# Attention stage: pair all probability blocks for the softmax sums, split each sum into two column pieces, and delay the copy and normalise steps

A Trainium2 kernel in raw Bass, reviewed for correctness before it was run.

## The reference

~~~python
import numpy as np
import jax
import jax.numpy as jnp
def _softmax(x, axis=-1):
    return jax.nn.softmax(x, axis=axis)
def _gelu(x):
    return jax.nn.gelu(x, approximate=True)
def _silu(x):
    return jax.nn.silu(x)
def _sigmoid(x):
    return jax.nn.sigmoid(x)
def _layernorm(x, axis=-1, eps=1e-05):
    m = jnp.mean(x, axis=axis, keepdims=True)
    v = jnp.var(x, axis=axis, keepdims=True)
    return (x - m) / jnp.sqrt(v + eps)
def _scatter_add(tgt, idx, src, axis=0):
    return tgt.at[idx].add(src)
def _segment_sum(src, seg, n):
    return jax.ops.segment_sum(src, seg, n)
kernel_name = 'mk_xattn_seq_d1_seqx_r2_6139e0'
def setup_inputs(seed: int=0):
    np.random.seed(seed)
    _w = jnp.asarray
    def _rec_inputs():
        import jax
        import jax.numpy as jnp
        _rk = jax.random.key(seed)
        x = -0.0002928 + 1 * jax.random.normal(jax.random.fold_in(_rk, 1), (4, 1024, 512), jnp.float32)
        _lenS = 1024 - jax.random.randint(jax.random.fold_in(_rk, 7), (4,), 0, max(1, 1024 // 4) + 1, jnp.int32)
        _lenS2 = 1024 - jax.random.randint(jax.random.fold_in(_rk, 8), (4,), 0, max(1, 1024 // 4) + 1, jnp.int32)
        _ctx_1024P = jax.random.normal(jax.random.fold_in(_rk, 11), (4, 16, 512), jnp.float32)
        _ctx_1024c = jax.random.dirichlet(jax.random.fold_in(_rk, 511), 0.3 * jnp.ones((16,), jnp.float32), (4, 1024))
        _ctx_1024t = jnp.einsum('bsk,bkd->bsd', _ctx_1024c, _ctx_1024P)
        _ctx_1024t = _ctx_1024t * jax.lax.rsqrt(jnp.mean(jnp.square(_ctx_1024t)) + 1e-12) * 0.953939
        ctx_1024 = -0.000514642 + 1.00011 * (_ctx_1024t + 0.3 * jax.random.normal(jax.random.fold_in(_rk, 611), (4, 1024, 512), jnp.float32))
        return (x, ctx_1024)
    x, ctx_1024 = _rec_inputs()
    def _L0_xattn_setup():
        import jax, jax.numpy as jnp
        import numpy as np
        D_MODEL = 512
        N_HEADS = 16
        D_FF = 2048
        BLOCK = 64
        ROUTER_H = 128
        NEG = -1000000000.0
        def _layernorm(x, g, b, eps=1e-05):
            mu = x.mean(-1, keepdims=True)
            var = ((x - mu) ** 2).mean(-1, keepdims=True)
            return (x - mu) * jax.lax.rsqrt(var + eps) * g + b
        def _block_sparse_self_attn(x, qkv_w, sa_out_w, sa_out_b, r_w1, r_b1, r_w2, r_b2):
            B, S, D = x.shape
            H, Dh = (N_HEADS, D // N_HEADS)
            nb = S // BLOCK
            qkv = x @ qkv_w.T
            q, k, v = jnp.split(qkv, 3, axis=-1)
            q = q.reshape(B, S, H, Dh).transpose(0, 2, 1, 3)
            kh = k.reshape(B, S, H, Dh).transpose(0, 2, 1, 3)
            vh = v.reshape(B, S, H, Dh).transpose(0, 2, 1, 3)
            scores = jnp.einsum('bhqd,bhkd->bhqk', q, kh) / jnp.sqrt(jnp.float32(D))
            block_repr = k.reshape(B, nb, BLOCK, D).mean(axis=2)
            r = jax.nn.relu(block_repr @ r_w1.T + r_b1) @ r_w2.T + r_b2
            keep0 = jax.nn.sigmoid(r[0, :, 0]) > 0.5
            allowed = keep0[:, None] & keep0[None, :]
            allowed_pos = jnp.repeat(jnp.repeat(allowed, BLOCK, 0), BLOCK, 1)
            scores = jnp.where(allowed_pos[None, None], scores, NEG)
            causal = jnp.triu(jnp.ones((S, S), bool), k=1)
            scores = jnp.where(causal[None, None], -jnp.inf, scores)
            p = jax.nn.softmax(scores, axis=-1)
            out = jnp.einsum('bhqk,bhkd->bhqd', p, vh)
            out = out.transpose(0, 2, 1, 3).reshape(B, S, D)
            return out @ sa_out_w.T + sa_out_b
        def _mha_cross(q_in, kv_in, in_w, in_b, out_w, out_b):
            B, S, D = q_in.shape
            M = kv_in.shape[1]
            H, Dh = (N_HEADS, D // N_HEADS)
            wq, wk, wv = jnp.split(in_w, 3, axis=0)
            bq, bk, bv = jnp.split(in_b, 3, axis=0)
            q = (q_in @ wq.T + bq).reshape(B, S, H, Dh).transpose(0, 2, 1, 3)
            k = (kv_in @ wk.T + bk).reshape(B, M, H, Dh).transpose(0, 2, 1, 3)
            v = (kv_in @ wv.T + bv).reshape(B, M, H, Dh).transpose(0, 2, 1, 3)
            scores = jnp.einsum('bhqd,bhkd->bhqk', q, k) / jnp.sqrt(jnp.float32(Dh))
            p = jax.nn.softmax(scores, axis=-1)
            out = jnp.einsum('bhqk,bhkd->bhqd', p, v).transpose(0, 2, 1, 3).reshape(B, S, D)
            return out @ out_w.T + out_b
        key = jax.random.key(seed)
        ks = jax.random.split(key, 24)
        B, S, M, D = (2, 1024, 512, D_MODEL)
        s = lambda k, shape, fan: jax.random.normal(k, shape, jnp.float32) * (1.0 / np.sqrt(fan))
        return {'tgt': jax.random.normal(ks[0], (B, S, D), jnp.float32), 'memory': jax.random.normal(ks[1], (B, M, D), jnp.float32), 'qkv_w': s(ks[2], (3 * D, D), D), 'sa_out_w': s(ks[3], (D, D), D), 'sa_out_b': jnp.zeros((D,), jnp.float32), 'r_w1': s(ks[4], (ROUTER_H, D), D), 'r_b1': jnp.zeros((ROUTER_H,), jnp.float32), 'r_w2': s(ks[5], (1, ROUTER_H), ROUTER_H), 'r_b2': jnp.zeros((1,), jnp.float32), 'ca_in_w': s(ks[6], (3 * D, D), D), 'ca_in_b': jnp.zeros((3 * D,), jnp.float32), 'ca_out_w': s(ks[7], (D, D), D), 'ca_out_b': jnp.zeros((D,), jnp.float32), 'ff_w1': s(ks[8], (D_FF, D), D), 'ff_b1': jnp.zeros((D_FF,), jnp.float32), 'ff_w2': s(ks[9], (D, D_FF), D_FF), 'ff_b2': jnp.zeros((D,), jnp.float32), 'n1_g': jnp.ones((D,), jnp.float32), 'n1_b': jnp.zeros((D,), jnp.float32), 'n2_g': jnp.ones((D,), jnp.float32), 'n2_b': jnp.zeros((D,), jnp.float32), 'n3_g': jnp.ones((D,), jnp.float32), 'n3_b': jnp.zeros((D,), jnp.float32)}
    _L0_xattn_all = _L0_xattn_setup()
    _L0_xattn_in = {k: v for k, v in _L0_xattn_all.items() if k in ('qkv_w', 'sa_out_w', 'sa_out_b', 'r_w1', 'r_b1', 'r_w2', 'r_b2', 'ca_in_w', 'ca_in_b', 'ca_out_w', 'ca_out_b', 'ff_w1', 'ff_b1', 'ff_w2', 'ff_b2', 'n1_g', 'n1_b', 'n2_g', 'n2_b', 'n3_g', 'n3_b')}
    del _L0_xattn_all
    return {'x': x, 'ctx_1024': ctx_1024, 'L0_xattn_qkv_w': _L0_xattn_in['qkv_w'], 'L0_xattn_sa_out_w': _L0_xattn_in['sa_out_w'], 'L0_xattn_sa_out_b': _L0_xattn_in['sa_out_b'], 'L0_xattn_r_w1': _L0_xattn_in['r_w1'], 'L0_xattn_r_b1': _L0_xattn_in['r_b1'], 'L0_xattn_r_w2': _L0_xattn_in['r_w2'], 'L0_xattn_r_b2': _L0_xattn_in['r_b2'], 'L0_xattn_ca_in_w': _L0_xattn_in['ca_in_w'], 'L0_xattn_ca_in_b': _L0_xattn_in['ca_in_b'], 'L0_xattn_ca_out_w': _L0_xattn_in['ca_out_w'], 'L0_xattn_ca_out_b': _L0_xattn_in['ca_out_b'], 'L0_xattn_ff_w1': _L0_xattn_in['ff_w1'], 'L0_xattn_ff_b1': _L0_xattn_in['ff_b1'], 'L0_xattn_ff_w2': _L0_xattn_in['ff_w2'], 'L0_xattn_ff_b2': _L0_xattn_in['ff_b2'], 'L0_xattn_n1_g': _L0_xattn_in['n1_g'], 'L0_xattn_n1_b': _L0_xattn_in['n1_b'], 'L0_xattn_n2_g': _L0_xattn_in['n2_g'], 'L0_xattn_n2_b': _L0_xattn_in['n2_b'], 'L0_xattn_n3_g': _L0_xattn_in['n3_g'], 'L0_xattn_n3_b': _L0_xattn_in['n3_b']}
def reference(x, ctx_1024, L0_xattn_qkv_w, L0_xattn_sa_out_w, L0_xattn_sa_out_b, L0_xattn_r_w1, L0_xattn_r_b1, L0_xattn_r_w2, L0_xattn_r_b2, L0_xattn_ca_in_w, L0_xattn_ca_in_b, L0_xattn_ca_out_w, L0_xattn_ca_out_b, L0_xattn_ff_w1, L0_xattn_ff_b1, L0_xattn_ff_w2, L0_xattn_ff_b2, L0_xattn_n1_g, L0_xattn_n1_b, L0_xattn_n2_g, L0_xattn_n2_b, L0_xattn_n3_g, L0_xattn_n3_b):
    import jax
    import jax.numpy as jnp
    def _L0_xattn_ref(tgt, memory, qkv_w, sa_out_w, sa_out_b, r_w1, r_b1, r_w2, r_b2, ca_in_w, ca_in_b, ca_out_w, ca_out_b, ff_w1, ff_b1, ff_w2, ff_b2, n1_g, n1_b, n2_g, n2_b, n3_g, n3_b):
        import jax, jax.numpy as jnp
        import numpy as np
        D_MODEL = 512
        N_HEADS = 16
        D_FF = 2048
        BLOCK = 64
        ROUTER_H = 128
        NEG = -1000000000.0
        def _layernorm(x, g, b, eps=1e-05):
            mu = x.mean(-1, keepdims=True)
            var = ((x - mu) ** 2).mean(-1, keepdims=True)
            return (x - mu) * jax.lax.rsqrt(var + eps) * g + b
        def _block_sparse_self_attn(x, qkv_w, sa_out_w, sa_out_b, r_w1, r_b1, r_w2, r_b2):
            B, S, D = x.shape
            H, Dh = (N_HEADS, D // N_HEADS)
            nb = S // BLOCK
            qkv = x @ qkv_w.T
            q, k, v = jnp.split(qkv, 3, axis=-1)
            q = q.reshape(B, S, H, Dh).transpose(0, 2, 1, 3)
            kh = k.reshape(B, S, H, Dh).transpose(0, 2, 1, 3)
            vh = v.reshape(B, S, H, Dh).transpose(0, 2, 1, 3)
            scores = jnp.einsum('bhqd,bhkd->bhqk', q, kh) / jnp.sqrt(jnp.float32(D))
            block_repr = k.reshape(B, nb, BLOCK, D).mean(axis=2)
            r = jax.nn.relu(block_repr @ r_w1.T + r_b1) @ r_w2.T + r_b2
            keep0 = jax.nn.sigmoid(r[0, :, 0]) > 0.5
            allowed = keep0[:, None] & keep0[None, :]
            allowed_pos = jnp.repeat(jnp.repeat(allowed, BLOCK, 0), BLOCK, 1)
            scores = jnp.where(allowed_pos[None, None], scores, NEG)
            causal = jnp.triu(jnp.ones((S, S), bool), k=1)
            scores = jnp.where(causal[None, None], -jnp.inf, scores)
            p = jax.nn.softmax(scores, axis=-1)
            out = jnp.einsum('bhqk,bhkd->bhqd', p, vh)
            out = out.transpose(0, 2, 1, 3).reshape(B, S, D)
            return out @ sa_out_w.T + sa_out_b
        def _mha_cross(q_in, kv_in, in_w, in_b, out_w, out_b):
            B, S, D = q_in.shape
            M = kv_in.shape[1]
            H, Dh = (N_HEADS, D // N_HEADS)
            wq, wk, wv = jnp.split(in_w, 3, axis=0)
            bq, bk, bv = jnp.split(in_b, 3, axis=0)
            q = (q_in @ wq.T + bq).reshape(B, S, H, Dh).transpose(0, 2, 1, 3)
            k = (kv_in @ wk.T + bk).reshape(B, M, H, Dh).transpose(0, 2, 1, 3)
            v = (kv_in @ wv.T + bv).reshape(B, M, H, Dh).transpose(0, 2, 1, 3)
            scores = jnp.einsum('bhqd,bhkd->bhqk', q, k) / jnp.sqrt(jnp.float32(Dh))
            p = jax.nn.softmax(scores, axis=-1)
            out = jnp.einsum('bhqk,bhkd->bhqd', p, v).transpose(0, 2, 1, 3).reshape(B, S, D)
            return out @ out_w.T + out_b
        x = _layernorm(tgt, n1_g, n1_b)
        tgt = tgt + _block_sparse_self_attn(x, qkv_w, sa_out_w, sa_out_b, r_w1, r_b1, r_w2, r_b2)
        x = _layernorm(tgt, n2_g, n2_b)
        tgt = tgt + _mha_cross(x, memory, ca_in_w, ca_in_b, ca_out_w, ca_out_b)
        x = _layernorm(tgt, n3_g, n3_b)
        ff = jax.nn.relu(x @ ff_w1.T + ff_b1) @ ff_w2.T + ff_b2
        return tgt + ff
    x = _L0_xattn_ref(x, ctx_1024, L0_xattn_qkv_w, L0_xattn_sa_out_w, L0_xattn_sa_out_b, L0_xattn_r_w1, L0_xattn_r_b1, L0_xattn_r_w2, L0_xattn_r_b2, L0_xattn_ca_in_w, L0_xattn_ca_in_b, L0_xattn_ca_out_w, L0_xattn_ca_out_b, L0_xattn_ff_w1, L0_xattn_ff_b1, L0_xattn_ff_w2, L0_xattn_ff_b2, L0_xattn_n1_g, L0_xattn_n1_b, L0_xattn_n2_g, L0_xattn_n2_b, L0_xattn_n3_g, L0_xattn_n3_b)
    return x
_drawn_inputs = setup_inputs
def setup_inputs(seed=0):
    import zlib
    import numpy as np
    out = dict(_drawn_inputs(seed))
    spreads = {'L0_xattn_sa_out_b': (0.0, 0.1),
     'L0_xattn_r_b1': (0.0, 0.8),
     'L0_xattn_ca_in_b': (0.0, 0.1),
     'L0_xattn_ca_out_b': (0.0, 0.1),
     'L0_xattn_ff_b1': (0.0, 0.1),
     'L0_xattn_ff_b2': (0.0, 0.1),
     'L0_xattn_n1_g': (1.0, 0.6),
     'L0_xattn_n1_b': (0.0, 0.1),
     'L0_xattn_n2_g': (1.0, 0.2),
     'L0_xattn_n2_b': (0.0, 0.464),
     'L0_xattn_n3_g': (1.0, 0.2),
     'L0_xattn_n3_b': (0.0, 0.1)}
    factors = {'L0_xattn_r_w1': 2.759, 'L0_xattn_r_w2': 5.697}
    for name, (base, spread) in spreads.items():
        noise = np.random.default_rng([zlib.crc32(name.encode()), seed]).standard_normal(out[name].shape)
        drawn = base * np.exp(spread * noise) if base else spread * noise
        out[name] = jnp.asarray(drawn.astype(out[name].dtype))
    for name, factor in factors.items():
        out[name] = (out[name] * factor).astype(out[name].dtype)
    return out
~~~

## The kernel before

This version passed the check below.

Parts that the change does not touch are left out, as marked.

~~~python
from contextlib import ExitStack
import concourse.bass as bass
from concourse import mybir
ALU = mybir.AluOpType
ACT = mybir.ActivationFunctionType
AX = mybir.AxisListType
F32 = mybir.dt.float32
F32R = mybir.dt.float32r
BF16 = mybir.dt.bfloat16
P = 128
B, S, D = 4, 1024, 512
H, DH = 16, 32
HG = P // DH
NG = H // HG
FF = 2048
BLOCK = 64
NBLK = S // BLOCK
TOK = 512
SUB = TOK // P
HALVES = S // TOK
TILES = B * HALVES
KC = D // P
KT = S // P
NEG = -1.0e9
CAUSAL = -1.0e30
EPS = 1e-5
AUG = 3 * DH
MASK_ROW, MAX_HI_ROW, MAX_LO_ROW = AUG, AUG + 1, AUG + 2
ROWS = AUG + 3
# ... lines 30 to 43 left out
class Semaphores:
    def __init__(self, nc, ctx, tag):
        self.nc, self.ctx, self.tag, self.all = nc, ctx, tag, []
    def __call__(self, name):
        self.all.append(self.ctx.enter_context(self.nc.semaphore(self.tag + name)))
        return self.all[-1]
    def clear(self):
        numbers = sorted(s.num for s in self.all)
        starts = [n for n in numbers if n - 1 not in numbers]
        with self.nc.Block() as block:
            @block.sync
            def _(sp):
                for start in starts:
# ... lines 57 to 59 left out
                    sp.sem_clear(range(start, end))
def three(pe, out, pairs, start, stop):
    last = None
    for n, (wh, wl, xh, xl) in enumerate(pairs):
# ... lines 64 to 67 left out
def router_stage(nc, keep, x_tiles, ln_g, ln_b, wk, r_w1, r_b1, r_w2, r_b2):
    with ExitStack() as ctx:
        sb = lambda name, shape, dt=F32: ctx.enter_context(nc.sbuf_tensor("r_" + name, shape, dt))
# ... lines 71 to 90 left out
        ps = ctx.enter_context(nc.psum_tensor("r_ps", [P, 4, 512], F32))
# ... lines 92 to 96 left out
        with nc.Block() as block:
# ... lines 98 to 119 left out
            def _(dve):
                dve.wait_ge(loaded_x, 16 * HALVES)
                for t in range(KT):
                    last = dve.bn_stats(stats[:, t, :], x[:, t, :])
# ... lines 124 to 155 left out
            def _(pe):
# ... lines 157 to 176 left out
                pe.wait_ge(relu_done, 1)
                pe.matmul(ps[:, 3, 0:NBLK], w2_all[:], hidden[:], start=True, stop=True).then_inc(logits, 1)
        sem.clear()
def projection_stage(nc, tag, ident, src, mix=None, norm=None, weights=(), chans=(), toks=None,
                     keep_xt=None):
    RING = 4
# ... lines 183 to 196 left out
    with ExitStack() as ctx:
        sb = lambda name, shape, dt=F32: ctx.enter_context(nc.sbuf_tensor(tag + name, shape, dt))
# ... lines 199 to 207 left out
        tr = ctx.enter_context(nc.psum_tensor(tag + "tr", [P, 2, TOK], F32))
        ring = ctx.enter_context(nc.psum_tensor(tag + "ring", [P, RING, 512], F32))
# ... lines 210 to 261 left out
        with nc.Block() as block:
# ... lines 263 to 365 left out
            def _(act):
                if small:
                    act.wait_ge(small_loaded, 16 * len(small))
                def prepare(numbers):
                    for u in numbers:
                        act.wait_ge(raw_loaded[u % 4], 16 * (u // 4 + 1))
                        act.copy(pieces[u][1], raw[:, u % 4, :]).then_inc(w_hi_done, 1)
                def split(i, b, s):
                    act.wait_ge(o_loaded, (i + 1) * 16)
                    if at_least(i, 1):
                        act.wait_ge(filled, mix_seq(i - 1, SUB - 1) + 1)
                    for c in range(KC):
                        act.copy(o_hi[:, c, :], o[:, c, :]).then_inc(o_hi_done, 1)
                def mixing(i, b, s):
                    pass
                def turning(i, b, s):
                    for c in range(KC):
# ... lines 383 to 388 left out
                        else:
                            act.copy(xt[:, c, :], tr[:, c % 2, :]).then_inc(turned_out, 1)
                def working(i, b, s, half):
                    for kind, k in halves[half]:
                        if kind == "chan":
                            uses = i * (n_chan // 4) + k // 4
                            act.wait_ge(emptied, work_seq(i, k) + 1)
                            if k >= 4 or at_least(i, 1):
                                act.wait_ge(hi_stored[k % 4], uses * 16)
                                act.wait_ge(lo_ready, i * n_chan + k - 3)
                            act.copy(part_hi[:, k % 4, :], full[:, k % 4, :]).then_inc(hi_ready, 1)
                schedule(act, prepare, split, mixing, turning, working)
            @block.gpsimd
            def _(pool):
# ... lines 403 to 405 left out
                if small:
                    pool.wait_ge(small_loaded, 16 * len(small))
                def prepare(numbers):
                    for u in numbers:
# ... lines 410 to 427 left out
                def turning(i, b, s):
                    for c in range(KC):
# ... lines 430 to 432 left out
                        pool.tensor_tensor(x_lo[:, s, c, :], xt[:, c, :], x_hi[:, s, c, :].bitcast(F32),
                                           ALU.subtract).then_inc(x_lo_done, 1)
                def working(i, b, s, half):
                    for kind, k in halves[half]:
                        if kind == "chan":
# ... lines 438 to 445 left out
            def _(dve):
# ... lines 447 to 476 left out
                def turning(i, b, s):
                    for c in range(KC):
                        dve.wait_ge(turned_out, i * KC + c + 1)
                        if c == 0 and at_least(i, 2):
                            if work:
                                dve.wait_ge(filled, work_seq(i - 2, len(work) - 1) + 1)
                            if keep_xt:
                                dve.wait_ge(xt_stored[s], b * 32)
                            dve.wait_ge(x_lo_done, (i - 1) * KC)
                        dve.tensor_copy(x_hi[:, s, c, :], xt[:, c, :]).then_inc(x_hi_done, 1)
                def working(i, b, s, half):
                    for n, (kind, k) in enumerate(halves[half]):
                        q = half * len(halves[0]) + n
# ... lines 490 to 495 left out
                        else:
                            if k == 0 and at_least(i, 2):
                                dve.wait_ge(tok_stored[s], b * 16 * NG)
                            if k == 0 and isinstance(i, int) and i == 0 and small:
                                dve.wait_ge(small_loaded, 16 * len(small))
                            out = tok_out[:, s, k, :]
                            ins = (dve.tensor_tensor(out, bank, tok_bias[:], ALU.add) if toks[1] is not None
# ... lines 503 to 506 left out
            def _(pe):
# ... lines 508 to 514 left out
                def mixing(i, b, s):
# ... lines 516 to 520 left out
                    for u in range(SUB):
                        bank_free(mix_seq(i, u), u, i)
                        cols = slice(u * P, (u + 1) * P)
                        three(pe, ring[:, u % RING, :],
                                     [(o_hi[:, c, cols], o_lo[:, c, cols], ow_hi[:, c, :], ow_lo[:, c, :])
                                      for c in range(KC)], True, True).then_inc(filled, 1)
                def turning(i, b, s):
                    if norm:
# ... lines 529 to 532 left out
                    for c in range(KC):
# ... lines 534 to 538 left out
                        last.then_inc(turned, 1)
                def working(i, b, s, half):
                    if not work:
                        return
                    if half == 0:
                        pe.wait_ge(x_lo_done, (i + 1) * KC)
                    for n, (kind, k) in enumerate(halves[half]):
                        q = half * len(halves[0]) + n
                        bank_free(work_seq(i, q), q, i)
                        if isinstance(i, int) and i == 0:
                            used = chans[k][0] // KC if kind == "chan" else toks[0]
                            pe.wait_ge(w_lo_done, n_mix_pieces + (used + 1) * KC)
                        bank = ring[:, q % RING, :]
                        if kind == "chan":
                            w, m = divmod(chans[k][0], KC)
                            cols = slice(m * P, (m + 1) * P)
                            pairs = [(w_hi[:, w, c, cols], w_lo[:, w, c, cols], x_hi[:, s, c, :], x_lo[:, s, c, :])
                                     for c in range(KC)]
                        else:
                            cols = slice(k * P, (k + 1) * P)
                            pairs = [(x_hi[:, s, c, cols], x_lo[:, s, c, cols], w_hi[:, toks[0], c, :],
                                      w_lo[:, toks[0], c, :]) for c in range(KC)]
                        three(pe, bank, pairs, True, True).then_inc(filled, 1)
                schedule(pe, prepare, split, mixing, turning, working)
        sem.clear()
def attention_stage(nc, tag, ident, q_hi, q_lo, k_hi, k_lo, v, out, keep=None, mask_qk=None,
                    mask_kq=None, ident_bf=None):
    causal = keep is not None
    N = B * NG
    SETS = 3
    steps = [(h, t, max(0, t * P - h * TOK) if causal else 0) for h in range(HALVES)
             for t in range((h + 1) * TOK // P if causal else KT)]
    last_step = {h: max(n for n, st in enumerate(steps) if st[0] == h) for h in range(HALVES)}
    NS, NBLOCKS = len(steps), len(steps) * HG
    UNITS = HG * KT
    PR = 6
    LAG = 3
    TURN_BANK = 2
    TURN, TURN_HEAD = NS - LAG, 2
    pairs, sums_of = [], {k: [] for k in range(NS)}
    for h in range(HALVES):
        begin, end = min(k for k, st in enumerate(steps) if st[0] == h), last_step[h]
        for k in range(begin, end - 2, 2):
            pairs.append(k)
            sums_of[k + 3].append(k)
        sums_of[end] += [end - 1, end]
    NP = len(pairs)
    CH = TOK // 4
    assert SETS * NS % PR == 0 and NBLOCKS % 2 == 0
    group_of = {}
    for k in range(NS):
        for i in sums_of[k]:
            group_of[i] = len(set(group_of.values()))
            if i in pairs:
                group_of[i + 1] = group_of[i]
    NGROUPS = len(set(group_of.values()))
    START = TURN * HG + TURN_HEAD
    free = []
    for at in range(NBLOCKS):
        k, j = divmod((START + at) % NBLOCKS, HG)
        free.append(150 + TOK - steps[k][2] if j in (0, 2) or (causal and j == 3 and not sums_of[k]) else 0)
    place, acc = [], 0.0
    unit_size = [0.3 + ((u % KT) + 1 if causal else KT) for u in range(UNITS)]
    for u in range(UNITS):
        x, at = acc / sum(unit_size) * sum(free), 0
        while x >= free[at]:
            x -= free[at]
            at += 1
        place.append(START + at - NBLOCKS)
        acc += unit_size[u]
    if causal:
        bank_of = [(0, 1, 2, 3, 0, 2, 0, 2)[u % KT] for u in range(UNITS)]
        reach = [(2, 3, 3, 4, 3, 2, 2, 2)[u % KT] for u in range(UNITS)]
    else:
        bank_of, reach = [u % 2 * 2 for u in range(UNITS)], [2] * UNITS
    next_units = [[[u for u in range(UNITS) if place[u] == k * HG + j] for j in range(HG)] for k in range(NS)]
    later_units = [[[u for u in range(UNITS) if place[u] + NBLOCKS == k * HG + j] for j in range(HG)]
                   for k in range(NS)]
    early_units = [u for u in range(UNITS) if place[u] < 0]
    with ExitStack() as ctx:
        sb = lambda name, shape, dt=F32: ctx.enter_context(nc.sbuf_tensor(tag + name, shape, dt))
        sem = Semaphores(nc, ctx, tag)
        qs = [sb(f"qs{p}", [P, HG, S], F32R) for p in range(SETS)]
        ks = [sb(f"ks{p}", [P, HG, S], F32R) for p in range(SETS)]
        vs = [sb(f"vs{p}", [P, KT, P]) for p in range(SETS)]
        probs = sb("probs", [P, PR, HG, TOK])
        ones = sb("ones", [P, DH])
        neg_max = sb("neg_max", [P, UNITS])
        max_hi = sb("max_hi", [UNITS, P], F32R)
        max_lo = sb("max_lo", [UNITS, P], F32R)
        sums = sb("sums", [P, HALVES, TOK])
        outs = sb("outs", [P, HALVES, TOK])
        nat = ctx.enter_context(nc.psum_tensor(tag + "nat", [P, 4, 512], F32))
        st_ps = ctx.enter_context(nc.psum_tensor(tag + "st", [P, 2, 512], F32))
        pv_ps = ctx.enter_context(nc.psum_tensor(tag + "pv", [P, 512], F32))
        sum_ps = ctx.enter_context(nc.psum_tensor(tag + "sum", [P, 512], F32))
        consts_set, ones_set, sp_passed = sem("consts_set"), sem("ones_set"), sem("sp_passed")
        paired = sem("paired")
        loaded = [sem(f"loaded{p}") for p in range(SETS)]
        rows_loaded = [sem(f"rows_loaded{p}") for p in range(SETS)]
        nat_ready, maxed, max_turned, max_split = sem("nat_ready"), sem("maxed"), sem("max_turned"), sem("max_split")
        st_ready, exped, weighed, summed = sem("st_ready"), sem("exped"), sem("weighed"), sem("summed")
# ... lines 641 to 644 left out
        LOADS = 7
        CONSTS = 4 * (SETS - 1)
        def schedule(eng, body):
# ... lines 648 to 652 left out
            for n in range(N - 3, N):
                body(n, n // SETS, n % SETS)
        def after(n, m, p):
            return (n + 1, m, p + 1) if p < SETS - 1 else (n + 1, m + 1, 0)
        def is_last(n):
            return isinstance(n, int) and n == N - 1
        with nc.Block() as block:
            @block.sync
            def _(sp):
                def load(n, m, p):
                    if at_least(n, SETS):
                        wait_alone(sp, weighed, (n - 2) * NS, sp_passed)
                    heads = "(h r) t -> r h t"
                    for row, part in ((0, q_hi), (1, q_hi), (2, q_lo)):
                        sp.dma_start(qs[p][row * DH:(row + 1) * DH].bitcast(F32),
                                     part[n].rearrange(heads, r=DH)).then_inc(loaded[p], 16)
                    for row, part in ((0, k_hi), (1, k_lo), (2, k_hi)):
                        sp.dma_start(ks[p][row * DH:(row + 1) * DH].bitcast(F32),
                                     part[n].rearrange(heads, r=DH)).then_inc(loaded[p], 16)
                    sp.dma_start(vs[p][:], v[n].rearrange("k p c -> p k c")).then_inc(loaded[p], 16)
                def rows(n, m, p):
                    wait_alone(sp, max_split, (n + 1) * 2, sp_passed)
                    for row, part in ((MAX_HI_ROW, max_hi), (MAX_LO_ROW, max_lo)):
                        sp.dma_start(qs[p][row:row + 1].bitcast(F32), part[:].bitcast(F32)).then_inc(rows_loaded[p], 16)
                def store(n, h):
                    wait_alone(sp, normalised, (n * HALVES + h + 1) * 4, sp_passed)
                    sp.dma_start(out[n][:, h * TOK:(h + 1) * TOK], outs[:, h, :]).then_inc(out_stored[h], 16)
                for n in range(2):
                    load(n, 0, n)
                sp.wait_ge(set0_made, 4)
                rows(0, 0, 0)
                sp.wait_ge(consts_set, CONSTS)
                def body(n, m, p):
                    if not (isinstance(n, int) and n >= N - 2):
                        load(*after(*after(n, m, p)))
                    if at_least(n, 1):
                        store(n - 1, 1)
                    store(n, 0)
                    if not is_last(n):
                        rows(*after(n, m, p))
                schedule(sp, body)
                store(N - 1, 1)
                for h in range(HALVES):
                    sp.wait_ge(out_stored[h], 16 * N)
            @block.gpsimd
            def _(pool):
                pool.memset(ones[:], 1.0).then_inc(ones_set, 1)
                pool.wait_ge(ones_set, 1)
                for p in range(1, SETS):
                    pool.memset(ks[p][AUG:ROWS].bitcast(F32), 1.0).then_inc(consts_set, 1)
                    pool.memset(qs[p][AUG:ROWS].bitcast(F32), 0.0).then_inc(consts_set, 1)
                pool.wait_ge(consts_set, 2 * (SETS - 1))
                def body(n, m, p):
                    for k in pairs:
                        first = steps[k + 1][2]
                        pool.wait_ge(exped, n * NBLOCKS + (k + 2) * HG)
                        pool.wait_ge(weighed, n * NS + k + 1)
                        for j in range(HG):
                            here, there = (probs[:, (p * NS + i) % PR, j, first:TOK] for i in (k, k + 1))
                            last = pool.tensor_tensor(here, here, there, ALU.add)
                        last.then_inc(paired, 1)
                schedule(pool, body)
            @block.vector
            def _(dve):
                def mask_rows(p, made):
                    if causal:
                        row = keep[AUG:AUG + 1, :].unsqueeze(1).to_broadcast([1, HG, S])
                        dve.tensor_copy(qs[p][AUG:AUG + 1], row).then_inc(made, 1)
                        dve.tensor_scalar(ks[p][AUG:AUG + 1], row, -NEG, NEG, ALU.mult, ALU.add).then_inc(made, 1)
                    else:
                        dve.memset(ks[p][AUG:AUG + 1].bitcast(F32), 0.0).then_inc(made, 2)
                dve.memset(ks[0][AUG:ROWS].bitcast(F32), 1.0).then_inc(set0_made, 1)
# ... lines 725 to 727 left out
                def maximum(n, u):
                    keys = ((u % KT) + 1) * P if causal else S
                    banks = 2 if keys > 512 else 1
                    dve.wait_ge(nat_ready, n * UNITS + u + 1)
                    if u == 0 and at_least(n, 1):
                        dve.wait_ge(max_turned, n)
                    dve.tensor_reduce(neg_max[:, u:u + 1], nat[:, bank_of[u]:bank_of[u] + banks, 0:keys // banks], AX.XY,
                                      ALU.max, negate=True).then_inc(maxed, 1)
                def split_max(n, before=None):
                    dve.wait_ge(max_turned, n + 1)
                    if before is not None:
                        dve.wait_ge(rows_loaded[before[2]], (before[1] + 1) * 32)
                    turned = nat[0:UNITS, TURN_BANK, 0:P]
                    dve.tensor_copy(max_hi[:], turned).then_inc(max_split, 1)
                    dve.wait_ge(max_split, n * 2 + 1)
                    dve.tensor_tensor(max_lo[:], turned, max_hi[:].bitcast(F32), ALU.subtract).then_inc(max_split, 1)
                def normalise(n, h, c):
                    cols = slice(c * CH, (c + 1) * CH)
                    done = (n * HALVES + h) * 4 + c
                    if c == 0:
                        dve.wait_ge(sums_copied, n * HALVES + h + 1)
                        dve.wait_ge(outs_copied, n * HALVES + h + 1)
                    dve.reciprocal(sums[:, h, cols], sums[:, h, cols]).then_inc(inverted, 1)
                    dve.wait_ge(inverted, done + 1)
                    dve.tensor_tensor(outs[:, h, cols], outs[:, h, cols], sums[:, h, cols],
                                      ALU.mult).then_inc(normalised, 1)
                for u in range(UNITS):
                    maximum(0, u)
                split_max(0)
                dve.wait_ge(consts_set, 2 * (SETS - 1))
                for p in range(1, SETS):
                    mask_rows(p, consts_set)
                for u in early_units:
                    maximum(1, u)
                def body(n, m, p):
                    nn = after(n, m, p)
                    for k, (h, t, _) in enumerate(steps):
                        for j in range(HG):
                            if k == TURN and j == TURN_HEAD and not is_last(n):
                                split_max(nn[0], (n, m, p))
                            if not is_last(n):
                                for u in next_units[k][j]:
                                    maximum(n + 1, u)
                            if not (isinstance(n, int) and n >= N - 2):
                                for u in later_units[k][j]:
                                    maximum(n + 2, u)
                            if j == HG // 2 and k < 4 and at_least(n, 1):
                                normalise(n - 1, 1, k)
                            if j == HG // 2 and 0 <= k - last_step[0] - 1 < 4:
                                normalise(n, 0, k - last_step[0] - 1)
                        if k == last_step[h]:
                            dve.wait_ge(weighed, n * NS + k + 1)
                            if at_least(n, 1):
                                dve.wait_ge(out_stored[h], n * 16)
                            dve.tensor_copy(outs[:, h, :], pv_ps[:]).then_inc(outs_copied, 1)
                schedule(dve, body)
                for c in range(4):
                    normalise(N - 1, 1, c)
            @block.scalar
            def _(act):
                def exponentials(n, p, k):
                    first = steps[k][2]
                    for j in range(HG):
                        blk = k * HG + j
                        act.wait_ge(st_ready, n * NBLOCKS + blk + 1)
                        if j == 0 and k >= PR:
                            act.wait_ge(summed, n * NGROUPS + group_of[k - PR] + 1)
                        elif j == 0 and at_least(n, 1):
                            act.wait_ge(summed, (n - 1) * NGROUPS + group_of[k - PR + NS] + 1)
                        act.activation(probs[:, (p * NS + k) % PR, j, first:TOK], st_ps[:, blk % 2, first:TOK],
                                       ACT.Exp).then_inc(exped, 1)
                exponentials(0, 0, 0)
                def body(n, m, p):
                    nn = after(n, m, p)
                    for k, (h, t, _) in enumerate(steps):
                        if k + 1 < NS:
                            exponentials(n, p, k + 1)
                        elif not is_last(n):
                            exponentials(nn[0], nn[2], 0)
                        if k == last_step[h]:
                            act.wait_ge(summed, n * NGROUPS + group_of[k] + 1)
                            if at_least(n, 1):
                                act.wait_ge(normalised, ((n - 1) * HALVES + h + 1) * 4)
                            act.copy(sums[:, h, :], sum_ps[:]).then_inc(sums_copied, 1)
                schedule(act, body)
            @block.tensor
            def _(pe):
                def max_scores(n, m, p, u):
                    j, t = divmod(u, KT)
                    keys = (t + 1) * P if causal else S
                    banks = 2 if keys > 512 else 1
                    width = keys // banks
                    rows = AUG + 1 if causal else AUG
                    if u == 0:
                        pe.wait_ge(loaded[p], (m + 1) * LOADS * 16)
                        if at_least(n, 1):
                            pe.wait_ge(max_turned, n)
                    if bank_of[u] == TURN_BANK and u <= TURN_BANK and at_least(n, 1):
                        pe.wait_ge(max_split, n * 2)
                    if u >= reach[u] or at_least(n, 1):
                        pe.wait_ge(maxed, n * UNITS + u + 1 - reach[u])
                    for bank in range(banks):
                        cols = max(width, 256)
                        diagonal = causal and bank == banks - 1
                        last = pe.matmul(nat[:, bank_of[u] + bank, 0:cols], qs[p][0:rows, j, t * P:(t + 1) * P],
                                         ks[p][0:rows, j, bank * width:bank * width + cols], start=True,
                                         stop=not diagonal)
                        if diagonal:
                            last = pe.matmul(nat[:, bank_of[u] + bank, width - P:width], ident_bf[:], mask_qk[:],
                                             start=False, stop=True)
                    last.then_inc(nat_ready, 1)
                def turn_max(n):
                    pe.wait_ge(maxed, (n + 1) * UNITS)
                    pe.transpose(nat[0:UNITS, TURN_BANK, 0:P], neg_max[:], ident[:]).then_inc(max_turned, 1)
                def scores(n, m, p, k, j):
                    h, t, first = steps[k]
                    blk = k * HG + j
                    if k == 0 and j == 0:
                        pe.wait_ge(rows_loaded[p], (m + 1) * 32)
                    if blk >= 2 or at_least(n, 1):
                        pe.wait_ge(exped, n * NBLOCKS + blk - 1)
                    lo = min(first, TOK - 256)
                    diagonal = causal and t * P >= h * TOK
                    last = pe.matmul(st_ps[:, blk % 2, lo:TOK], ks[p][0:ROWS, j, t * P:(t + 1) * P],
                                     qs[p][0:ROWS, j, h * TOK + lo:(h + 1) * TOK], start=True,
                                     stop=not diagonal)
                    if diagonal:
                        last = pe.matmul(st_ps[:, blk % 2, first:first + P], ident_bf[:], mask_kq[:],
                                         start=False, stop=True)
                    last.then_inc(st_ready, 1)
                def weigh(n, p, k):
                    h, t, first = steps[k]
                    pe.wait_ge(exped, n * NBLOCKS + (k + 1) * HG)
                    if t == 0 and (h or at_least(n, 1)):
                        pe.wait_ge(outs_copied, n * HALVES + h)
                    for j in range(HG):
                        last = pe.matmul(pv_ps[j * DH:(j + 1) * DH, first:TOK], vs[p][:, t, j * DH:(j + 1) * DH],
                                         probs[:, (p * NS + k) % PR, j, first:TOK],
                                         start=(t == 0), stop=(k == last_step[h]), skip_group_check=True)
                    last.then_inc(weighed, 1)
                def sum_up(n, p, i):
                    h, t, first = steps[i]
                    if i in pairs:
                        pe.wait_ge(paired, n * NP + pairs.index(i) + 1)
                    if t == 0 and (h or at_least(n, 1)):
                        pe.wait_ge(sums_copied, n * HALVES + h)
                    for j in range(HG):
                        last = pe.matmul(sum_ps[j * DH:(j + 1) * DH, first:TOK], ones[:],
                                         probs[:, (p * NS + i) % PR, j, first:TOK], start=(t == 0),
                                         stop=(i == last_step[h]), skip_group_check=True)
                    last.then_inc(summed, 1)
                pe.wait_ge(set0_made, 4)
                for u in range(UNITS):
                    max_scores(0, 0, 0, u)
                turn_max(0)
                pe.wait_ge(ones_set, 1)
                pe.wait_ge(consts_set, CONSTS)
                for u in early_units:
                    max_scores(1, 0, 1, u)
                for j in range(HG):
                    scores(0, 0, 0, 0, j)
                def body(n, m, p):
                    nn = after(n, m, p)
                    for k in range(NS):
                        following = (n, m, p, k + 1) if k + 1 < NS else None if is_last(n) else (*nn, 0)
                        for j in range(HG):
                            if following:
                                scores(*following, j)
                            if k == TURN and j == TURN_HEAD and not is_last(n):
                                turn_max(nn[0])
                            if not is_last(n):
                                for u in next_units[k][j]:
                                    max_scores(*nn, u)
                            if not (isinstance(n, int) and n >= N - 2):
                                for u in later_units[k][j]:
                                    max_scores(*after(*nn), u)
                            if j == 1:
                                weigh(n, p, k)
                            if j == HG - 1:
                                for i in sums_of[k]:
                                    sum_up(n, p, i)
                schedule(pe, body)
        sem.clear()
def mlp_stage(nc, xt_hi, xt_lo, x_src, w1, b1, w2, b2, out):
    NC = FF // P
    LAG, RING = 2, 4
    with ExitStack() as ctx:
        sb = lambda name, shape, dt=F32: ctx.enter_context(nc.sbuf_tensor("m_" + name, shape, dt))
        sem = Semaphores(nc, ctx, "m_")
        w1_hi = sb("w1_hi", [P, NC, KC, P], F32R)
        w1_lo = sb("w1_lo", [P, NC, KC, P], F32R)
        w2_hi = sb("w2_hi", [P, NC, D], F32R)
        w2_lo = sb("w2_lo", [P, NC, D], F32R)
        raw = sb("raw", [P, 4, D])
        x_hi = sb("x_hi", [P, KC, TOK], F32R)
        x_lo = sb("x_lo", [P, KC, TOK], F32R)
        x = sb("x", [P, SUB, D])
        b1_sb = sb("b1", [P, NC])
        b2_sb = sb("b2", [P, D])
        hid = sb("hid", [P, RING, TOK])
        hid_hi = sb("hid_hi", [P, RING, TOK], F32R)
        hid_lo = sb("hid_lo", [P, RING, TOK], F32R)
        h_ps = ctx.enter_context(nc.psum_tensor("m_h_ps", [P, RING, 512], F32))
        o_ps = ctx.enter_context(nc.psum_tensor("m_o_ps", [P, SUB, 512], F32))
# ... lines 932 to 935 left out
        h_filled, relu_done, hid_hi_done, hid_lo_done = (sem("h_filled"), sem("relu_done"), sem("hid_hi_done"),
                                                         sem("hid_lo_done"))
        multiplied, summed, stored = sem("multiplied"), sem("summed"), sem("stored")
        pieces = []
        for c in range(NC):
            pieces.append((w1.rearrange("(k p) f -> p k f", p=P)[:, :, c * P:(c + 1) * P],
                           w1_hi[:, c].rearrange("p k f -> p (k f)"), w1_lo[:, c].rearrange("p k f -> p (k f)")))
            pieces.append((w2[c * P:(c + 1) * P, :], w2_hi[:, c, :], w2_lo[:, c, :]))
        AHEAD = 3
        with nc.Block() as block:
            @block.sync
            def _(sp):
# ... lines 948 to 959 left out
                def load_x(i, b, s):
                    if at_least(i, 1):
                        wait_alone(sp, stored, i * 16, sp_passed)
                    sp.dma_start(x[:], x_src[b, s]).then_inc(x_loaded, 16)
                def store(i, b, s):
                    wait_alone(sp, summed, (i + 1) * SUB, sp_passed)
                    sp.dma_start(out[b, s], x[:]).then_inc(stored, 16)
                load_xt(0, 0, 0)
# ... lines 968 to 984 left out
            def _(act):
                def split(u):
                    act.wait_ge(raw_loaded[u % 4], 16 * (u // 4 + 1))
                    act.copy(pieces[u][1], raw[:, u % 4, :]).then_inc(w_hi_done, 1)
                for u in range(2 * AHEAD):
                    split(u)
# ... lines 991 to 1027 left out
            def _(dve):
                def finish(i):
                    dve.wait_ge(multiplied, (i + 1) * NC)
                    dve.wait_ge(biased, (i + 1) * SUB)
                    for u in range(SUB):
                        dve.tensor_tensor(x[:, u, :], o_ps[:, u, :], x[:, u, :], ALU.add).then_inc(summed, 1)
                def body(i, b, s):
                    for c in range(NC):
# ... lines 1036 to 1045 left out
            def _(pe):
                def hidden(i, c):
# ... lines 1048 to 1053 left out
                    three(pe, h_ps[:, c % RING, :],
                          [(w1_hi[:, c, k, :], w1_lo[:, c, k, :], x_hi[:, k, :], x_lo[:, k, :])
                           for k in range(KC)], True, True).then_inc(h_filled, 1)
                def multiply(i, c):
                    if isinstance(i, int) and i == 0:
                        pe.wait_ge(w_lo_done, 2 * c + 2)
                    pe.wait_ge(hid_lo_done, i * NC + c + 1)
                    if c == 0 and at_least(i, 1):
                        pe.wait_ge(summed, i * SUB)
                    for u in range(SUB):
                        cols = slice(u * P, (u + 1) * P)
# ... lines 1065 to 1079 left out
def layer(nc, a, y):
    def dram(name, shape):
        return nc.dram_tensor(name, shape, F32, kind="Internal").ap()
# ... lines 1083 to 1097 left out
    with ExitStack() as ctx:
        sb = lambda name, shape, dt=F32: ctx.enter_context(nc.sbuf_tensor(name, shape, dt))
# ... lines 1100 to 1103 left out
        made, biases_loaded = (ctx.enter_context(nc.semaphore(n)) for n in ("made", "biases_loaded"))
        with nc.Block() as block:
            @block.gpsimd
            def _(pool):
                tiles = ((ident, 0.0, ALU.not_equal, 1.0, 1, -1), (ident_bf, 0.0, ALU.not_equal, 1.0, 1, -1),
                         (mask_qk, 0.0, ALU.is_ge, CAUSAL, 1, -1), (mask_kq, 0.0, ALU.is_ge, CAUSAL, -1, 1))
                for t, value, *_ in tiles:
                    pool.memset(t[:], value).then_inc(made, 1)
                pool.wait_ge(made, len(tiles))
                for t, _, op, fill, row, col in tiles:
                    pool.affine_select(out=t[:], in_=t[:], compare_op=op, fill=fill, base=0,
                                       pattern=[[col, P]], channel_multiplier=row).then_inc(made, 1)
                pool.wait_ge(made, 2 * len(tiles))
            @block.sync
            def _(sp):
# ... lines 1119 to 1158 left out
def kernel(**inputs):
# ... lines 1160 to 1180 left out
    for name, v in arrays.items():
        v = np.ascontiguousarray(v)
        feeds[f"in_{name}"] = v
        aps[name] = nc.dram_tensor(f"in_{name}", v.shape, mybir.dt.from_np(v.dtype), kind="ExternalInput").ap()
    y = nc.dram_tensor("out_y", (B, S, D), F32, kind="ExternalOutput").ap()
# ... lines 1186 to 1189 left out
~~~

## The change

The change lightens the softmax-denominator work on the TensorEngine. GpSimd now adds every two neighbouring probability blocks, so no block is summed alone. The ones-matmul of each pair is cut into two column pieces that run three and four steps later, giving one small piece per step. The copy of the sums, the normalisation and the store of the first half move later to match, and the sums of the last pairs spill into the next group's first steps.

~~~diff
--- before.py
+++ after.py
@@ -574,30 +574,22 @@
     PR = 6
     LAG = 3
     TURN_BANK = 2
     TURN, TURN_HEAD = NS - LAG, 2
-    pairs, sums_of = [], {k: [] for k in range(NS)}
-    for h in range(HALVES):
-        begin, end = min(k for k, st in enumerate(steps) if st[0] == h), last_step[h]
-        for k in range(begin, end - 2, 2):
-            pairs.append(k)
-            sums_of[k + 3].append(k)
-        sums_of[end] += [end - 1, end]
+    pairs = list(range(0, NS, 2))
+    summing = [[((i + 3 + c) // NS, i, c) for i in pairs for c in range(2) if (i + 3 + c) % NS == k]
+               for k in range(NS)]
     NP = len(pairs)
+    COPY, NORMALISE = 3, 4
+    after_half = lambda k, lag: [(h, (last_step[h] + lag) // NS) for h in range(HALVES)
+                                 if (last_step[h] + lag) % NS == k]
     CH = TOK // 4
     assert SETS * NS % PR == 0 and NBLOCKS % 2 == 0
-    group_of = {}
-    for k in range(NS):
-        for i in sums_of[k]:
-            group_of[i] = len(set(group_of.values()))
-            if i in pairs:
-                group_of[i + 1] = group_of[i]
-    NGROUPS = len(set(group_of.values()))
     START = TURN * HG + TURN_HEAD
     free = []
     for at in range(NBLOCKS):
         k, j = divmod((START + at) % NBLOCKS, HG)
-        free.append(150 + TOK - steps[k][2] if j in (0, 2) or (causal and j == 3 and not sums_of[k]) else 0)
+        free.append(150 + TOK - steps[k][2] if j in (0, 2) else 0)
     place, acc = [], 0.0
     unit_size = [0.3 + ((u % KT) + 1 if causal else KT) for u in range(UNITS)]
     for u in range(UNITS):
         x, at = acc / sum(unit_size) * sum(free), 0
@@ -686,11 +678,11 @@
                     if not (isinstance(n, int) and n >= N - 2):
                         load(*after(*after(n, m, p)))
                     if at_least(n, 1):
                         store(n - 1, 1)
-                    store(n, 0)
                     if not is_last(n):
                         rows(*after(n, m, p))
+                    store(n, 0)
                 schedule(sp, body)
                 store(N - 1, 1)
                 for h in range(HALVES):
                     sp.wait_ge(out_stored[h], 16 * N)
@@ -770,12 +762,13 @@
                                     maximum(n + 1, u)
                             if not (isinstance(n, int) and n >= N - 2):
                                 for u in later_units[k][j]:
                                     maximum(n + 2, u)
-                            if j == HG // 2 and k < 4 and at_least(n, 1):
-                                normalise(n - 1, 1, k)
-                            if j == HG // 2 and 0 <= k - last_step[0] - 1 < 4:
-                                normalise(n, 0, k - last_step[0] - 1)
+                            if j == HG // 2:
+                                for c in range(4):
+                                    for half, back in after_half(k, NORMALISE + c):
+                                        if at_least(n, back):
+                                            normalise(n - back, half, c)
                         if k == last_step[h]:
                             dve.wait_ge(weighed, n * NS + k + 1)
                             if at_least(n, 1):
                                 dve.wait_ge(out_stored[h], n * 16)
@@ -790,27 +783,31 @@
                     for j in range(HG):
                         blk = k * HG + j
                         act.wait_ge(st_ready, n * NBLOCKS + blk + 1)
                         if j == 0 and k >= PR:
-                            act.wait_ge(summed, n * NGROUPS + group_of[k - PR] + 1)
+                            act.wait_ge(summed, n * NS + (k - PR) // 2 * 2 + 2)
                         elif j == 0 and at_least(n, 1):
-                            act.wait_ge(summed, (n - 1) * NGROUPS + group_of[k - PR + NS] + 1)
+                            act.wait_ge(summed, (n - 1) * NS + (k - PR + NS) // 2 * 2 + 2)
                         act.activation(probs[:, (p * NS + k) % PR, j, first:TOK], st_ps[:, blk % 2, first:TOK],
                                        ACT.Exp).then_inc(exped, 1)
+                def copy_sums(n, h):
+                    act.wait_ge(summed, n * NS + last_step[h] + 1)
+                    if at_least(n, 1):
+                        act.wait_ge(normalised, ((n - 1) * HALVES + h + 1) * 4)
+                    act.copy(sums[:, h, :], sum_ps[:]).then_inc(sums_copied, 1)
                 exponentials(0, 0, 0)
                 def body(n, m, p):
                     nn = after(n, m, p)
                     for k, (h, t, _) in enumerate(steps):
                         if k + 1 < NS:
                             exponentials(n, p, k + 1)
                         elif not is_last(n):
                             exponentials(nn[0], nn[2], 0)
-                        if k == last_step[h]:
-                            act.wait_ge(summed, n * NGROUPS + group_of[k] + 1)
-                            if at_least(n, 1):
-                                act.wait_ge(normalised, ((n - 1) * HALVES + h + 1) * 4)
-                            act.copy(sums[:, h, :], sum_ps[:]).then_inc(sums_copied, 1)
+                        for half, back in after_half(k, COPY):
+                            if at_least(n, back):
+                                copy_sums(n - back, half)
                 schedule(act, body)
+                copy_sums(N - 1, HALVES - 1)
             @block.tensor
             def _(pe):
                 def max_scores(n, m, p, u):
                     j, t = divmod(u, KT)
@@ -864,18 +861,20 @@
                         last = pe.matmul(pv_ps[j * DH:(j + 1) * DH, first:TOK], vs[p][:, t, j * DH:(j + 1) * DH],
                                          probs[:, (p * NS + k) % PR, j, first:TOK],
                                          start=(t == 0), stop=(k == last_step[h]), skip_group_check=True)
                     last.then_inc(weighed, 1)
-                def sum_up(n, p, i):
+                def sum_up(n, p, i, c):
                     h, t, first = steps[i]
-                    if i in pairs:
-                        pe.wait_ge(paired, n * NP + pairs.index(i) + 1)
-                    if t == 0 and (h or at_least(n, 1)):
-                        pe.wait_ge(sums_copied, n * HALVES + h)
+                    if c == 0:
+                        pe.wait_ge(paired, n * NP + i // 2 + 1)
+                        if t == 0 and (h or at_least(n, 1)):
+                            pe.wait_ge(sums_copied, n * HALVES + h)
+                    mid = (first + TOK) // 2
+                    cols = slice(first, mid) if c == 0 else slice(mid, TOK)
                     for j in range(HG):
-                        last = pe.matmul(sum_ps[j * DH:(j + 1) * DH, first:TOK], ones[:],
-                                         probs[:, (p * NS + i) % PR, j, first:TOK], start=(t == 0),
-                                         stop=(i == last_step[h]), skip_group_check=True)
+                        last = pe.matmul(sum_ps[j * DH:(j + 1) * DH, cols], ones[:],
+                                         probs[:, (p * NS + i) % PR, j, cols], start=(t == 0),
+                                         stop=(i + 1 == last_step[h]), skip_group_check=True)
                     last.then_inc(summed, 1)
                 pe.wait_ge(set0_made, 4)
                 for u in range(UNITS):
                     max_scores(0, 0, 0, u)
@@ -903,11 +902,16 @@
                                     max_scores(*after(*nn), u)
                             if j == 1:
                                 weigh(n, p, k)
                             if j == HG - 1:
-                                for i in sums_of[k]:
-                                    sum_up(n, p, i)
+                                for back, i, c in summing[k]:
+                                    if at_least(n, back):
+                                        sum_up(n - back, p - back, i, c)
                 schedule(pe, body)
+                for k in range(NS):
+                    for back, i, c in summing[k]:
+                        if back:
+                            sum_up(N - 1, (N - 1) % SETS, i, c)
         sem.clear()
 def mlp_stage(nc, xt_hi, xt_lo, x_src, w1, b1, w2, b2, out):
     NC = FF // P
     LAG, RING = 2, 4
~~~

## The check

The check is the build for the chip, then a run in the instruction-level simulator with its race detector on. The run must end, and the outputs must be finite and agree with the reference within bounds. The ways it can end:

A. it passes
B. a data race: two accesses to the same memory (SBUF, PSUM or DRAM) that nothing orders, a PSUM bank conflict among them
C. a semaphore race: a wait that different increments can meet, or an increment or clear that is not ordered with a wait and can change what the wait sees
D. deadlock or hang: instructions wait on each other for ever, whether the build finds the cycle, the simulator stops, or the run times out
E. NaN or inf turns up in an output or on the way
F. wrong values: finite, but they differ from the reference by more than the check allows
G. a read of memory that was never written or still holds another tile's data, or an access out of bounds
H. the build refuses the kernel: no space, an operand or instruction that the hardware rules do not allow, or a check of the builder such as low-precision accumulation
I. the chip stops the program with an error

## The review, before the run

**Step tables.** The causal stage has `NS` = 12 and `last_step` {0: 3, 1: 11}. The cross stage has `NS` = 16 and {0: 7, 1: 15}. `summing` yields exactly one piece per step, in the order (0,0), (0,1), (2,0), (2,1) and so on. The last three pieces of a group have back = 1 and land at k = 0, 1, 2 of the next. The tail loop emits them for `N - 1`.

**`summed`.** There are `NS` increments per group, and piece (i, c) is number i + c + 1. The wait `n * NS + (k - PR) // 2 * 2 + 2` therefore covers both pieces of the pair in the reused slot. The copy waits for `last_step[h] + 1`, which is 4 and 12 (causal) or 8 and 16 (cross). Both are correct.

**`probs` slots.** `p - back` can be -1. Then -12 + i matches 24 + i, and -16 + i matches 32 + i, modulo 6. Pool waits for `weighed` of the even step before adding in place. The weighing of the odd step precedes its pair's sums in PE order. Safe.

**`paired`.** There are `NP` per group, and the wait is `n * NP + i // 2 + 1`. Safe.

**`sum_ps` reuse.** A piece with c = 0 and t = 0 waits for `sums_copied`. The copy runs on ACT at the step of the half's last piece (k = 6 or 10, or k = 2 of the next group), and PE needs it one step later. Nothing before that piece waits on the copy, so there is no cycle.

**`sums`, `outs`, stores.** Normalising the second half falls at k = 3..6 of the next group, and the first half at 7..10 (cross 11..14). The order of counts in `normalised` is preserved. `rows` now precedes `store(n, 0)`, so the next maxima do not wait for the later normalisation.

**Maximum placement.** Only the causal placement changes. PE and DVE walk the same positions, and `reach` and `bank_of` are untouched.

**Uninitialised reads.** Each pair's even step starts at or left of its odd step, so the summed columns are all written.

**Least trusted: the start flag in `sum_up`.** The two pieces of a pair write different columns of one bank, in the same quadrant per j, and both carry `start=(t == 0)`. The Trainium skill's "PSUM — Partial Sum Buffer" says that a starting matmul clears the written bits over the whole 2 KiB bank in the quadrants it writes, while leaving the data. A later matmul without start overwrites where the bit is clear.

Second half, causal stage:
- Pair 4, c = 0, start: writes columns 0..255 and sets their bits.
- Pair 4, c = 1, start: clears all the quadrant's bits, then sets 256..511.
- Pair 6, c = 0, no start: finds 0..255 clear and overwrites. Keys 0..255 are lost from the sum.
- Pair 8, c = 0 then accumulates onto this wrong base.

Queries 512..767 are divided by too small a sum. With uniform weights the factor is 513/257, about 2.0, falling to 768/512 = 1.5. In the cross stage, pair 2 overwrites pair 0 in columns 0..255 of the first half, and pair 10 does so to pair 8 in the second. A quarter of the keys is lost, a factor of about 1.33.

The causal first half escapes: pair 2 begins at column 256, where the bits are still set. Columns 256..511 are right everywhere.

`skip_group_check=True` silences the group check, and the semaphores order everything, so no race is reported. The sums stay positive, since the causal case keeps the query's own key block (t = 4 or 5) and the cross case keeps 768 keys. The result is finite. The cross-attention error is a sizeable part of a residual term, well beyond the accuracy the hi/lo splitting aims for. Starting only with `c == 0` would be right, because piece c = 1 would then find clear bits and overwrite.

Chances: A 7%, B 3%, C 1%, D 4%, E 2%, F 80%, G 1%, H 2%, I 0%.

Forecast: F

## The result

The version gave wrong values.

~~~text
output 0 (4, 1024, 512): relative error 1.108e-01 (under 2e-2 is asked for); farthest at (0, 720, 87): -2.8079068660736084 for -1.5921847820281982
~~~

## The repair

A later version passed the same check. Against the failing version:

~~~diff
--- before.py
+++ after.py
@@ -866,19 +866,19 @@
                     h, t, first = steps[i]
                     if c == 0:
                         pe.wait_ge(paired, n * NP + i // 2 + 1)
                         if t == 0 and (h or at_least(n, 1)):
                             pe.wait_ge(sums_copied, n * HALVES + h)
                     mid = (first + TOK) // 2
                     cols = slice(first, mid) if c == 0 else slice(mid, TOK)
                     for j in range(HG):
                         last = pe.matmul(sum_ps[j * DH:(j + 1) * DH, cols], ones[:],
-                                         probs[:, (p * NS + i) % PR, j, cols], start=(t == 0),
+                                         probs[:, (p * NS + i) % PR, j, cols], start=(t == 0 and c == 0),
                                          stop=(i + 1 == last_step[h]), skip_group_check=True)
                     last.then_inc(summed, 1)
                 pe.wait_ge(set0_made, 4)
                 for u in range(UNITS):
                     max_scores(0, 0, 0, u)
                 turn_max(0)
                 pe.wait_ge(ones_set, 1)
                 pe.wait_ge(consts_set, CONSTS)
                 for u in early_units:
~~~

## Why

The fault is the start flag in `sum_up`. The change cuts each pair's ones-matmul into two pieces, `cols = slice(first, mid) if c == 0 else slice(mid, TOK)`, and gives both `start=(t == 0)`. Before the change, one matmul per `j` covered `first:TOK`, so a half's sum had a single start over all its columns.

For a given `j`, both pieces write the same partitions, `j * DH:(j + 1) * DH`. With `DH` = 32 that is one quadrant of the single `sum_ps` bank. The Trainium skill's "PSUM — Partial Sum Buffer" says that a starting matmul clears the written bits over the whole bank in its quadrants and leaves the data. A later matmul without start overwrites where the bit is clear.

Take the causal stage, second half, steps 4 to 11, whose pairs are 4, 6, 8 and 10:

1. Pair 4, c = 0, start: columns 0..255 hold the sum over keys 0..255, bits set.
2. Pair 4, c = 1, start: every bit of the quadrant is cleared, then those of 256..511 are set.
3. Pair 6, c = 0, no start: columns 0..255 have clear bits, so keys 256..511 replace keys 0..255.
4. Pair 8, c = 0 adds to that wrong base. Pair 10 begins at column 256.

The denominators of queries 512..767 therefore lack keys 0..255, while `weigh` still counts them in the numerator. The cross stage repeats this in columns 0..255 of both halves: pair 2 replaces pair 0, and pair 10 replaces pair 8. The causal first half escapes because its pair 2 starts at column 256, where the bits are still set.

The tool's farthest point, `(0, 720, 87)`, fits. Token 720 is column 208 of the second half, wrong in both stages. With uniform weights its causal sum would keep 465 of 721 keys, which makes the output of that attention about 1.55 times too large. The values stay finite because each sum still holds some positive exponentials, those of the query's own key block among them in the causal stage.

The repair is one expression, `start=(t == 0 and c == 0)`. The c = 0 piece of the first pair clears the whole quadrant and writes its own columns. The c = 1 piece finds its columns clear and overwrites them, which removes the previous half's sums. It also leaves the bits of columns 0..255 set, so later pairs accumulate everywhere. This cures the sum.

No other line of the change differs in the version that passed. The new `summed` counts, `after_half`, the later copy and normalise, the moved `store(n, 0)` and the changed `free` list did not cause this failure.

The evidence does not show how the error of 1.108e-01 divides between the two attention stages. No intermediate sums were printed.

## On a chip

Yes, on trn2 it would divide by too small a sum in the same columns and raise no error. This rests on the Trainium skill's "PSUM — Partial Sum Buffer", which reports the bank-wide clearing of bits as measured on silicon and says only a comparison with a reference catches it; the kernel itself was not run on a chip.

## The review in hindsight

The review was right. What decided it was following the written bits piece by piece, "Pair 6, c = 0, no start: finds 0..255 clear and overwrites", rather than accepting that the two pieces use disjoint columns. It also named the columns at risk, and the farthest error at token 720 lies among its "Queries 512..767". Its proposed change, starting only with `c == 0`, is the line of the repair.

One step was left loose. The review called the error "well beyond the accuracy the hi/lo splitting aims for" without carrying the factors of 1.33 to 2.0 through the residual to the output, so the size of the failure was judged and not estimated.

## What to carry to other kernels

When one accumulating matmul is cut into column pieces within a bank, recheck the start flag: on trn2 a start clears the written bits of the whole bank in its quadrants, not only those of the columns it writes. Where the pieces write the same partitions, no other sum is open in that bank and quadrant, and the pieces of the first step are all issued before any later step, check that the first piece alone starts; the others then find clear bits and overwrite. A cut along columns and `skip_group_check=True` deserve a hand trace of the bits, since here the build and the race detector said nothing and only the comparison of values failed.
